# Reordering the attention, mixture, statistics and key-copy work within each pipeline step across the Activation, Vector and Tensor engines

A Trainium2 kernel in raw Bass, reviewed for correctness before it was run.

## The reference

~~~python
import numpy as np
import jax
import jax.numpy as jnp
def _softmax(x, axis=-1):
    return jax.nn.softmax(x, axis=axis)
def _gelu(x):
    return jax.nn.gelu(x, approximate=True)
def _silu(x):
    return jax.nn.silu(x)
def _sigmoid(x):
    return jax.nn.sigmoid(x)
def _layernorm(x, axis=-1, eps=1e-05):
    m = jnp.mean(x, axis=axis, keepdims=True)
    v = jnp.var(x, axis=axis, keepdims=True)
    return (x - m) / jnp.sqrt(v + eps)
def _scatter_add(tgt, idx, src, axis=0):
    return tgt.at[idx].add(src)
def _segment_sum(src, seg, n):
    return jax.ops.segment_sum(src, seg, n)
kernel_name = 'mk_flamingo_gated_d1_seqx_r2_539c44'
def setup_inputs(seed: int=0):
    np.random.seed(seed)
    _w = jnp.asarray
    def _rec_inputs():
        import jax
        import jax.numpy as jnp
        _rk = jax.random.key(seed)
        x = 7.22e-05 + 1 * jax.random.normal(jax.random.fold_in(_rk, 1), (16, 256, 2048), jnp.float32)
        _lenS = 256 - jax.random.randint(jax.random.fold_in(_rk, 7), (16,), 0, max(1, 256 // 4) + 1, jnp.int32)
        _lenS2 = 256 - jax.random.randint(jax.random.fold_in(_rk, 8), (16,), 0, max(1, 256 // 4) + 1, jnp.int32)
        _ctx_4096P = jax.random.normal(jax.random.fold_in(_rk, 11), (16, 16, 2048), jnp.float32)
        _ctx_4096c = jax.random.dirichlet(jax.random.fold_in(_rk, 511), 0.3 * jnp.ones((16,), jnp.float32), (16, 256))
        _ctx_4096t = jnp.einsum('bsk,bkd->bsd', _ctx_4096c, _ctx_4096P)
        _ctx_4096t = _ctx_4096t * jax.lax.rsqrt(jnp.mean(jnp.square(_ctx_4096t)) + 1e-12) * 0.953939
        ctx_4096 = 4.13588e-05 + 0.999923 * (_ctx_4096t + 0.3 * jax.random.normal(jax.random.fold_in(_rk, 611), (16, 256, 2048), jnp.float32))
        _g = jax.random.normal(jax.random.fold_in(_rk, 9001), (2, 1), jnp.float32)
        _g = jnp.sign(_g) * jnp.maximum(jnp.abs(_g), 1.0) + (_g == 0) * 1.0
        g_xattn = _g[0]
        g_ffn = _g[1]
        return (x, ctx_4096, g_xattn, g_ffn)
    x, ctx_4096, g_xattn, g_ffn = _rec_inputs()
    def _L0_xattn_setup():
        import jax, jax.numpy as jnp
        import numpy as np
        HEADS = 8
        WINDOW = 16
        def _pointwise(W, b, t):
            return jnp.einsum('oc,bct->bot', W, t) + b[None, :, None]
        key = jax.random.key(seed)
        ks = jax.random.split(key, 10)
        B, C, T = (4, 256, 2048)
        s = 0.02
        return {'x': jax.random.normal(ks[0], (B, C, T), jnp.float32), 'cond': jax.random.normal(ks[1], (B, C, T), jnp.float32), 'Wq': jax.random.normal(ks[2], (C, C), jnp.float32) * s, 'bq': jnp.zeros((C,), jnp.float32), 'Wk': jax.random.normal(ks[3], (C, C), jnp.float32) * s, 'bk': jnp.zeros((C,), jnp.float32), 'Wv': jax.random.normal(ks[4], (C, C), jnp.float32) * s, 'bv': jnp.zeros((C,), jnp.float32), 'Wo': jax.random.normal(ks[5], (C, C), jnp.float32) * s, 'bo': jnp.zeros((C,), jnp.float32)}
    _L0_xattn_all = _L0_xattn_setup()
    _L0_xattn_in = {k: v for k, v in _L0_xattn_all.items() if k in ('Wq', 'bq', 'Wk', 'bk', 'Wv', 'bv', 'Wo', 'bo')}
    del _L0_xattn_all
    def _L0_ffn_setup():
        import jax, jax.numpy as jnp
        import numpy as np
        K_TOP = 8
        key = jax.random.key(seed)
        k1, k2, k3 = jax.random.split(key, 3)
        B, S, H, E = (4, 2048, 2048, 64)
        hidden_states = jax.random.normal(k1, (B, S, H), dtype=jnp.float32)
        router_weight = jax.random.normal(k2, (E, H), dtype=jnp.float32)
        router_bias = jnp.zeros((E,), dtype=jnp.float32)
        expert_bias = jax.random.normal(k3, (E, H), dtype=jnp.float32) * 0.1
        return {'hidden_states': hidden_states, 'router_weight': router_weight, 'router_bias': router_bias, 'expert_bias': expert_bias}
    _L0_ffn_all = _L0_ffn_setup()
    _L0_ffn_in = {k: v for k, v in _L0_ffn_all.items() if k in ('router_weight', 'router_bias', 'expert_bias')}
    del _L0_ffn_all
    return {'x': x, 'ctx_4096': ctx_4096, 'g_xattn': g_xattn, 'g_ffn': g_ffn, 'L0_xattn_Wq': _L0_xattn_in['Wq'], 'L0_xattn_bq': _L0_xattn_in['bq'], 'L0_xattn_Wk': _L0_xattn_in['Wk'], 'L0_xattn_bk': _L0_xattn_in['bk'], 'L0_xattn_Wv': _L0_xattn_in['Wv'], 'L0_xattn_bv': _L0_xattn_in['bv'], 'L0_xattn_Wo': _L0_xattn_in['Wo'], 'L0_xattn_bo': _L0_xattn_in['bo'], 'L0_ffn_router_weight': _L0_ffn_in['router_weight'], 'L0_ffn_router_bias': _L0_ffn_in['router_bias'], 'L0_ffn_expert_bias': _L0_ffn_in['expert_bias']}
def reference(x, ctx_4096, g_xattn, g_ffn, L0_xattn_Wq, L0_xattn_bq, L0_xattn_Wk, L0_xattn_bk, L0_xattn_Wv, L0_xattn_bv, L0_xattn_Wo, L0_xattn_bo, L0_ffn_router_weight, L0_ffn_router_bias, L0_ffn_expert_bias):
    import jax
    import jax.numpy as jnp
    def _L0_xattn_ref(x, cond, Wq, bq, Wk, bk, Wv, bv, Wo, bo):
        import jax, jax.numpy as jnp
        import numpy as np
        HEADS = 8
        WINDOW = 16
        def _pointwise(W, b, t):
            return jnp.einsum('oc,bct->bot', W, t) + b[None, :, None]
        B, C, T = x.shape
        H, W = (HEADS, WINDOW)
        hd = C // H
        scale = hd ** (-0.5)
        pad_left = W // 2
        pad_right = W - pad_left - 1
        q = _pointwise(Wq, bq, x)
        k = _pointwise(Wk, bk, cond)
        v = _pointwise(Wv, bv, cond)
        k = jnp.pad(k, ((0, 0), (0, 0), (pad_left, pad_right)))
        v = jnp.pad(v, ((0, 0), (0, 0), (pad_left, pad_right)))
        idx = jnp.arange(T)[:, None] + jnp.arange(W)[None, :]
        k_win = k[:, :, idx].reshape(B, H, hd, T, W)
        v_win = v[:, :, idx].reshape(B, H, hd, T, W)
        qh = q.reshape(B, H, hd, T)
        dots = jnp.einsum('bhdt,bhdtw->bhtw', qh, k_win) * scale
        attn = jax.nn.softmax(dots, axis=-1)
        out = jnp.einsum('bhtw,bhdtw->bhdt', attn, v_win)
        out = out.reshape(B, C, T)
        return _pointwise(Wo, bo, out)
    def _L0_ffn_ref(hidden_states, router_weight, router_bias, expert_bias):
        import jax, jax.numpy as jnp
        import numpy as np
        K_TOP = 8
        B, S, H = hidden_states.shape
        E = router_weight.shape[0]
        T = B * S
        flat = hidden_states.reshape(T, H)
        logits = jnp.einsum('th,eh->te', flat, router_weight) + router_bias
        scores = jax.nn.softmax(logits, axis=-1)
        topk_w, topk_idx = jax.lax.top_k(scores, K_TOP)
        w_sum = topk_w.sum(axis=-1, keepdims=True)
        w_dense = jnp.zeros((T, E), dtype=scores.dtype).at[jnp.arange(T)[:, None], topk_idx].add(topk_w)
        bias_mix = jnp.einsum('te,eh->th', w_dense, expert_bias)
        out = flat * w_sum + bias_mix
        return out.reshape(B, S, H)
    x = x + jnp.tanh(g_xattn[0]) * _L0_xattn_ref(_layernorm(x, axis=-1), ctx_4096, L0_xattn_Wq, L0_xattn_bq, L0_xattn_Wk, L0_xattn_bk, L0_xattn_Wv, L0_xattn_bv, L0_xattn_Wo, L0_xattn_bo)
    x = x + jnp.tanh(g_ffn[0]) * _L0_ffn_ref(_layernorm(x, axis=-1), L0_ffn_router_weight, L0_ffn_router_bias, L0_ffn_expert_bias)
    return x
_drawn_inputs = setup_inputs
def setup_inputs(seed=0):
    import zlib
    import numpy as np
    out = dict(_drawn_inputs(seed))
    spreads = {'L0_xattn_bq': (0.0, 0.8),
     'L0_xattn_bk': (0.0, 0.8),
     'L0_xattn_bv': (0.0, 0.1),
     'L0_xattn_bo': (0.0, 0.1),
     'L0_ffn_router_bias': (0.0, 0.763)}
    factors = {'L0_xattn_Wq': 4.0, 'L0_xattn_Wk': 4.158}
    for name, (base, spread) in spreads.items():
        noise = np.random.default_rng([zlib.crc32(name.encode()), seed]).standard_normal(out[name].shape)
        drawn = base * np.exp(spread * noise) if base else spread * noise
        out[name] = jnp.asarray(drawn.astype(out[name].dtype))
    for name, factor in factors.items():
        out[name] = (out[name] * factor).astype(out[name].dtype)
    return out
~~~

## The kernel before

This version passed the check below.

Parts that the change does not touch are left out, as marked.

~~~python
from contextlib import ExitStack
import concourse.bass as bass
from concourse import mybir
F32 = mybir.dt.float32
F32R = mybir.dt.float32r
BF16 = mybir.dt.bfloat16
F16 = mybir.dt.float16
I32 = mybir.dt.int32
ALU = mybir.AluOpType
ACT = mybir.ActivationFunctionType
AX = mybir.AxisListType.X
P = 128
SUB = 32
HPG = 4
WINDOW = 16
LEFT = WINDOW // 2
KEYS = 48
CHUNK = 512
NB = CHUNK // SUB
HALF = NB // 2
UNITS = 4
EPS = 1e-5
NEG = -1e30
RSQRT_SEED = 0x5F3759DF
SCORE_SLOTS = 4
TOP = 2.0 ** 14
TINY = 1e-30
def gated_window_attention_and_router(nc, x, ctx, g_xattn, g_ffn, wqT, bq, wkT, bk, wvT, bv, woT, bo,
                                      wrT, rbias, experts, out):
    B, C, T = x.shape
    G = C // P
    NCH = T // CHUNK
    N = B * NCH
    E = wrT.shape[1]
    TB = CHUNK // P
    HD = C // 8
    SCALE = float(HD) ** -0.5
    assert HD == SUB and G == 2 and NCH == 4 and HPG * HD == P and B % 2 == 0
    with ExitStack() as stack:
        def sb(name, shape, dt=F32):
            return stack.enter_context(nc.sbuf_tensor(name, shape, dt))
        def bank(name):
            return stack.enter_context(nc.psum_tensor(name, [P, 512], F32))
        def sem(name):
            return stack.enter_context(nc.semaphore(name))
# ... lines 46 to 179 left out
        def live(b, c, off):
            return not isinstance(b, int) or 0 <= NCH * b + c + off < N
        def final(b, g, j):
            return (b + 1) * (NCH * G) + NCH * g + j + 1
        def finishing(b, c):
            if c == 3 and seq(b - 1):
                return 0, 1
            if c == 0 and seq(b - 2):
                return 1, 2
            return None
        def seq(b):
            return not isinstance(b, int) or 0 <= b < B
        def need(eng, s, value):
            if not isinstance(value, int) or value > 0:
                eng.wait_ge(s, value)
        def walk(eng, step):
# ... lines 196 to 208 left out
            step(B + 1, 0, 1 - B % 2)
        def place(c, off):
            return (c + off) % NCH, (c + off) // NCH
        def cols(ch):
            return slice(ch * CHUNK, (ch + 1) * CHUNK)
        def part(words, k):
            v = words.bitcast(F16)
            axes = " ".join(f"a{i}" for i in range(len(v.shape) - 1))
# ... lines 217 to 219 left out
        def _(sp):
            sp.dma_start(x_in[:, :, cols(0)], x[0, :, cols(0)].rearrange("(g p) t -> p g t", g=G)).then_inc(x_ld[0], 16)
            sp.dma_start(c_in[:], ctx[0, :, cols(0)].rearrange("(g p) t -> p g t", g=G)).then_inc(ctx_in, 16)
            for ch in range(1, NCH):
                sp.dma_start(x_in[:, :, cols(ch)],
                             x[0, :, cols(ch)].rearrange("(g p) t -> p g t", g=G)).then_inc(x_ld[ch], 16)
            sp.dma_start(wq_raw[:], wqT.rearrange("(g p) o -> p g o", g=G)).then_inc(w_ld, 16)
            for i, w in enumerate((wkT, wvT, woT)):
# ... lines 228 to 239 left out
            def step(b, c, par):
# ... lines 241 to 254 left out
                if live(b, c, 5) and live(b, c, 1):
                    ch, db = place(c, 5)
                    rows_in = address(x[b + db, :, cols(ch)].rearrange("(g p) t -> p g t", g=G))
                    need(sp, xl_rdy, done(1, b, c, 1, 0))
                    sp.dma_start(x_in[:, :, cols(ch)], rows_in).then_inc(x_ld[ch], 16)
            walk(sp, step)
            for g in range(G):
# ... lines 262 to 264 left out
        def _(pool):
# ... lines 266 to 285 left out
            pool.memset(q_diag[:], 0.0).then_inc(zeros, 1)
            pool.memset(v_diag[:], 0.0).then_inc(zeros, 1)
            pool.memset(prob[:], 0.0).then_inc(zeros, 1)
            pool.wait_ge(zeros, 5)
            pool.memset(ex[E:E + 1, :], 1.0).then_inc(consts, 1)
            pool.wait_ge(consts, 15)
            NEWTON = 15
            def inverse_root(chain, base, mv, rs, neg_mean, ready):
                k = [0]
                def link(ins):
                    k[0] += 1
                    ins.then_inc(chain, 1)
                    pool.wait_ge(chain, base + k[0])
                    pool.tensor_tensor(pool_pad[:], ident[:, 0:1], ident[:, 0:1], ALU.mult)
# ... lines 300 to 308 left out
                assert k[0] == NEWTON
                pool.tensor_scalar(neg_mean[:], mv[:, :, 0], -1.0, None, ALU.mult).then_inc(ready, 1)
            def ln1(b):
                need(pool, aggr1, (b + 1) * (G + 1))
# ... lines 313 to 315 left out
            def step(b, c, par):
                if c == 3 and seq(b + 1) and live(b, c, 0):
                    ln1(b + 1)
                def x_low():
                    ch, _ = place(c, 1)
                    need(pool, xh_rdy, done(1, b, c, 1, 0))
                    pool.tensor_tensor(x_lo[:], x_in[:, :, cols(ch)], x_hi[:], ALU.subtract).then_inc(xl_rdy, 1)
                if live(b, c, 1) and c < 3:
                    x_low()
                if live(b, c, 2):
                    need(pool, ch_rdy, done(1, b, c, 2, 0))
                    pool.tensor_tensor(c_lo[:], c_in[:], c_hi[:], ALU.subtract).then_inc(cl_rdy, 1)
                if live(b, c, 1) and c == 3:
                    x_low()
                def normalise(u):
                    need(pool, iv_rdy, done(UNITS, b, c, 0, u))
                    pool.tensor_tensor(score[:, u], score[:, u],
                                       p_inv[:, u, :].unsqueeze(2).to_broadcast([P, HALF, KEYS]),
                                       ALU.mult).then_inc(pm_rdy, 1)
                def low(u):
                    need(pool, ph_rdy, done(UNITS, b, c, 0, u))
                    pool.tensor_tensor(part(prob[:, u % 2], 1)[:, :, 0:KEYS], score[:, u],
                                       part(prob[:, u % 2], 0)[:, :, 0:KEYS], ALU.subtract).then_inc(pl_rdy, 1)
                if live(b, c, 0):
                    normalise(0)
# ... lines 341 to 346 left out
                    low(3)
                if c == 0 and seq(b - 1):
                    need(pool, aggr2, b * (G + 1))
                    pool.tensor_tensor(pool_pad[:], ident[:, 0:1], ident[:, 0:1], ALU.mult)
                    inverse_root(root2, (b - 1) * NEWTON, mv_x1, rs_x1, neg_mean_x1, ln2_rdy)
            walk(pool, step)
        @block.scalar
        def _(act):
            act.wait_ge(w_ld, 16 * 13)
            act.activation(gate_a[:], gates[:, 0:1], ACT.Tanh).then_inc(gate_rdy, 1)
            act.activation(gate_f[:], gates[:, 1:2], ACT.Tanh).then_inc(gate_rdy, 1)
            act.wait_ge(gate_rdy, 3)
            for i, k in enumerate("kvo"):
                act.activation(w_hi[k][:], x1[1][:, :, i * C:(i + 1) * C], ACT.Copy,
                               ).then_inc(w_high, 1)
            act.wait_ge(zeros, 5)
            def step(b, c, par):
                def spread_queries(g):
                    need(act, q_mm, done(2, b, c, 0, g))
                    need(act, s_mm, done(UNITS, b, c, -1, UNITS - 1))
                    for h in range(HPG):
                        r = slice(SUB * h, SUB * (h + 1))
                        act.activation(q_diag[r, g, :, r], ps_s[g][r, :].rearrange("p (n i) -> p n i", i=SUB),
                                       ACT.Identity, bias=bias["q"][r, g:g + 1]).then_inc(q_rdy, 1)
                if live(b, c, 0):
                    spread_queries(0)
                if live(b, c, -1):
                    for g in range(G):
                        need(act, av_mm, done(2, b, c, -1, g))
                        need(act, o_mm, done(2, b, c, -2, 1))
                        need(act, al_rdy, done(2, b, c, -2, g))
                        act.activation(att_hi[:, g], ps_a[g][:], ACT.Copy,
                                       scale=v_unscale[:, (c - 1) % 2, g:g + 1]).then_inc(ah_rdy, 1)
                if live(b, c, 0):
                    for g in range(G):
                        if g == 0:
                            need(act, vs_rdy, done(3, b, c, 0, 2))
                        act.activation(part(v_pair[:, g], 0), values[:, g, c * CHUNK:(c + 1) * CHUNK + SUB],
                                       ACT.Copy, scale=v_scale[:, g:g + 1]).then_inc(vh_rdy, 1)
                if live(b, c, 0):
                    spread_queries(1)
                def centre():
                    ch, db = place(c, 1)
                    need(act, x_ld[ch], (b + db + 1) * 16)
                    need(act, ln1_rdy, b + db + 1)
                    for g in range(G):
                        act.activation(x_in[:, g, cols(ch)], x_in[:, g, cols(ch)], ACT.Identity,
                                       bias=neg_mean_in[:, g:g + 1]).then_inc(xc_rdy, 1)
                def x_high():
                    ch, _ = place(c, 1)
                    need(act, xc_rdy, done(2, b, c, 1, 1))
                    need(act, q_mm, done(2, b, c, 0, 1))
                    act.activation(x_hi[:], x_in[:, :, cols(ch)], ACT.Copy).then_inc(xh_rdy, 1)
                if live(b, c, 1) and c < 3:
                    centre()
                if live(b, c, 1) and c < 3:
                    x_high()
                if live(b, c, 2):
                    need(act, ctx_in, done(1, b, c, 2, 0) * 16)
                    need(act, k_mm, done(2, b, c, 1, 1))
                    need(act, cl_rdy, done(1, b, c, 1, 0))
                    act.activation(c_hi[:], c_in[:], ACT.Copy).then_inc(ch_rdy, 1)
                if live(b, c, 1) and c == 3:
                    centre()
                    x_high()
                def exponent(u):
                    need(act, sh_rdy, done(UNITS, b, c, 0, u))
                    act.activation(score[:, u], score[:, u], ACT.Exp, scale=SCALE).then_inc(e_rdy, 1)
                def high(u):
                    need(act, pm_rdy, done(UNITS, b, c, 0, u))
                    need(act, pt_rdy, done(UNITS, b, c, 0, u - 2))
                    act.activation(part(prob[:, u % 2], 0)[:, :, 0:KEYS], score[:, u], ACT.Copy).then_inc(ph_rdy, 1)
                if live(b, c, 0):
                    exponent(0)
                    exponent(1)
                if c == 2 and seq(b - 1):
                    need(act, wt_mm, b)
                    act.activation(wd_t[:], ps_t[0:E + 1, 0:G * P].rearrange("e (g p) -> e g p", g=G),
                                   ACT.Copy).then_inc(wt_rdy, 1)
                def copy_rows(g):
                    need(act, t_mm, done(2, b, c, -1, g))
                    need(act, r_mm, done(1, b, c, -2, 0))
                    act.activation(x1_t[:, g], ps_t[:].rearrange("p (k t) -> p k t", k=TB), ACT.Copy).then_inc(xt_rdy, 1)
                ch, _ = place(c, 2)
                at = slice(LEFT + ch * CHUNK, LEFT + (ch + 1) * CHUNK)
                def copy_values(g):
                    need(act, v_mm, done(2, b, c, 2, g))
                    need(act, vl_rdy, done(2, b, c, -1, 1))
                    act.activation(values[:, g, at], ps_j[g][:], ACT.Identity,
                                   bias=bias["v"][:, g:g + 1]).then_inc(v_rdy, 1)
                def copy_keys(g):
                    need(act, k_mm, done(2, b, c, 2, g))
                    need(act, s_mm, done(UNITS, b, c, -1, UNITS - 1))
                    act.activation(keys[:, g, at], ps_j[g][:], ACT.Identity,
                                   bias=bias["k"][:, g:g + 1]).then_inc(k_rdy, 1)
                if live(b, c, 0):
                    exponent(2)
# ... lines 444 to 451 left out
                if live(b, c, 2):
                    copy_values(1)
                if c == 1 and seq(b - 1):
                    need(act, lg_rdy, b * G)
                    for g in range(G):
                        for j in range(2):
                            act.activation(lg[:, g, j], lg[:, g, j], ACT.Exp, bias=neg_top[:, g:g + 1],
                                           accum_out=z_all[:, g, j:j + 1]).then_inc(le_rdy, 1)
                if c == 3 and seq(b + 1):
                    need(act, ln1_rdy, b + 2)
                    need(act, q_mm, done(2, b, c, 0, 1))
                    for g in range(G):
                        act.activation(w_hi["q"][:, g], wq_raw[:, g], ACT.Copy, scale=rs_in[:, g:g + 1]).then_inc(wqh_rdy, 1)
                if live(b, c, -1):
                    copy_rows(1)
                if live(b, c, 0):
                    high(2)
                if live(b, c, 2):
                    copy_keys(0)
                if live(b, c, 0):
                    high(3)
                if live(b, c, 2):
                    copy_keys(1)
            walk(act, step)
        @block.vector
        def _(dve):
            dve.wait_ge(gate_rdy, 2)
            dve.wait_ge(w_ld, 16 * 13)
            wo_staged = x1[1][:, :, 2 * C:3 * C]
            dve.tensor_scalar(wo_staged, wo_staged, gate_a[:], None, ALU.mult).then_inc(gate_rdy, 1)
            dve.tensor_scalar(bias["o"][:], bias["o"][:], gate_a[:], None, ALU.mult).then_inc(sum_rdy, 1)
            for i, k in enumerate("kvo"):
                dve.wait_ge(w_high, i + 1)
                dve.tensor_tensor(w_lo[k][:], x1[1][:, :, i * C:(i + 1) * C], w_hi[k][:], ALU.subtract).then_inc(w_low, 1)
            dve.wait_ge(sum_mm, 1)
            dve.tensor_copy(wr_sum[:], ps_r[:, 0:E]).then_inc(sum_rdy, 1)
            dve.memset(pad[:, 3:4], 0.0).then_inc(fin_rdy, NCH * G)
            for g in range(G):
                dve.memset(pad[:, 4 + g:5 + g], 0.0).then_inc(out_st[g], 16)
            dve.wait_ge(sum_rdy, 2)
            dve.wait_ge(zeros, 5)
            def stats_in(ch):
                for g in range(G):
                    dve.bn_stats(st_in[:, g, ch], x_in[:, g, cols(ch)]).then_inc(st1_rdy, 1)
            def aggregate_in(b):
                need(dve, st1_rdy, b * (NCH * G) + NCH * G)
                dve.memset(pad[:, 1:2], 0.0).then_inc(aggr1, 1)
                for g in range(G):
                    dve.bn_aggr(mv_in[:, g], st_in[:, g]).then_inc(aggr1, 1)
            for ch in range(NCH):
                dve.wait_ge(x_ld[ch], 16)
                stats_in(ch)
            aggregate_in(0)
            ROUTER = 12
            def step(b, c, par):
                def spread(g):
                    need(dve, vh_rdy, done(2, b, c, 0, g))
                    dve.scalar_tensor_tensor(part(v_pair[:, g], 1), values[:, g, c * CHUNK:(c + 1) * CHUNK + SUB],
                                             v_scale[:, g:g + 1], part(v_pair[:, g], 0),
                                             ALU.mult, ALU.subtract).then_inc(vl_rdy, 1)
                    need(dve, vl_rdy, done(2, b, c, 0, g))
                    need(dve, av_mm, done(2, b, c, -1, g))
                    for h in range(HPG):
                        r = slice(SUB * h, SUB * (h + 1))
                        dve.transpose(v_diag[r, g, :, r],
                                      v_pair[r, g].rearrange("p (n i) -> p n i", i=SUB)).then_inc(vd_rdy, 1)
                def shift(u):
                    s = ps_s[u % 2][:, 0:HALF * KEYS].rearrange("p (n k) -> p n k", k=KEYS)
                    need(dve, s_mm, done(UNITS, b, c, 0, u))
                    dve.tensor_reduce(neg_max[:, u], s, AX, ALU.max, negate=True).then_inc(mx_rdy, 1)
                    need(dve, mx_rdy, done(UNITS, b, c, 0, u))
                    need(dve, pl_rdy, done(UNITS, b, c, 0, u - SCORE_SLOTS))
                    dve.tensor_tensor(score[:, u], s, neg_max[:, u, :].unsqueeze(2).to_broadcast([P, HALF, KEYS]),
                                      ALU.add).then_inc(sh_rdy, 1)
                def invert(u):
                    need(dve, e_rdy, done(UNITS, b, c, 0, u))
                    dve.tensor_reduce(p_sum[:, u], score[:, u], AX, ALU.add).then_inc(su_rdy, 1)
                    need(dve, su_rdy, done(UNITS, b, c, 0, u))
                    dve.reciprocal(p_inv[:, u], p_sum[:, u]).then_inc(iv_rdy, 1)
                def turn(u):
                    need(dve, pl_rdy, done(UNITS, b, c, 0, u))
                    need(dve, av_mm, done(2, b, c, -1, u // 2))
                    dve.transpose(prob_t[:, u // 2, (u % 2) * CHUNK:(u % 2 + 1) * CHUNK],
                                  prob[:, u % 2].rearrange("p n k -> p (n k)")).then_inc(pt_rdy, 1)
                def residual(g):
                    ch, db = place(c, -1)
                    buf = x1[(par if db == 0 else 1 - par)]
                    need(dve, o_mm, done(2, b, c, -1, g))
                    need(dve, res_in, done(1, b, c, -1, 0) * 16)
                    if ch == 0:
                        need(dve, out_st[g], b * 16)
                    dve.scalar_tensor_tensor(buf[:, g, cols(ch)], ps_j[g][:], bias["o"][:, g:g + 1], x_res[:, g],
                                             ALU.add, ALU.add).then_inc(x1_rdy, 1)
                def stats_x1(g):
                    ch, db = place(c, -1)
                    buf = x1[(par if db == 0 else 1 - par)]
                    need(dve, x1_rdy, done(2, b, c, -1, g))
                    dve.bn_stats(st_x1[:, g, ch], buf[:, g, cols(ch)]).then_inc(st2_rdy, 1)
                def finish(g, back, j):
                    buf = x1[par if back == 2 else 1 - par]
                    need(dve, mix_mm, (b - back) * (NCH * G) + NCH * g + j + 1)
                    dve.scalar_tensor_tensor(buf[:, g, cols(j)], buf[:, g, cols(j)], row_a[:, g:g + 1],
                                             ps_j[j % 2][:], ALU.mult, ALU.add).then_inc(fin_rdy, 1)
                if live(b, c, -1):
                    for g in range(G):
                        need(dve, ah_rdy, done(2, b, c, -1, g))
                        dve.scalar_tensor_tensor(att_lo[:, g], ps_a[g][:], v_unscale[:, (c - 1) % 2, g:g + 1],
                                                 att_hi[:, g], ALU.mult, ALU.subtract).then_inc(al_rdy, 1)
                if finishing(b, c):
                    for j in (2, 3):
                        finish(*finishing(b, c), j)
                if live(b, c, 0):
                    shift(0)
                    spread(0)
                if live(b, c, -1):
                    residual(0)
                if live(b, c, 0):
                    shift(1)
                if live(b, c, -1):
                    residual(1)
                    stats_x1(0)
                    stats_x1(1)
                if c == 0 and seq(b - 1):
                    need(dve, st2_rdy, b * (NCH * G))
                    dve.memset(pad[:, 2:3], 0.0).then_inc(aggr2, 1)
                    for g in range(G):
                        dve.bn_aggr(mv_x1[:, g], st_x1[:, g]).then_inc(aggr2, 1)
                if live(b, c, 0):
                    invert(0)
                    shift(2)
                    invert(1)
                if c == 1 and seq(b - 1):
                    router_logits(b)
                if live(b, c, 0):
                    shift(3)
                    invert(2)
                    invert(3)
                    spread(1)
                    turn(0)
                    turn(1)
                if c == 3 and seq(b + 1):
                    need(dve, wqh_rdy, (b + 2) * G)
                    for g in range(G):
                        dve.scalar_tensor_tensor(w_lo["q"][:, g], wq_raw[:, g], rs_in[:, g:g + 1], w_hi["q"][:, g],
                                                 ALU.mult, ALU.subtract).then_inc(wql_rdy, 1)
                if live(b, c, 2):
                    ch, _ = place(c, 2)
                    need(dve, v_rdy, done(2, b, c, 2, 1))
                    dve.tensor_reduce(v_max[:, :, ch], values[:, :, LEFT + ch * CHUNK:LEFT + (ch + 1) * CHUNK],
                                      AX, ALU.max, apply_absolute_value=True).then_inc(vm_rdy, 1)
                if live(b, c, 1):
                    ch, _ = place(c, 1)
                    first, last = max(ch - 1, 0), min(ch + 1, NCH - 1)
                    slot = v_unscale[:, ch % 2]
                    need(dve, vm_rdy, done(1, b, c, 2 if live(b, c, 2) else 1, 0))
                    dve.tensor_reduce(v_top[:], v_max[:, :, first:last + 1], AX, ALU.max).then_inc(vs_rdy, 1)
                    need(dve, vs_rdy, done(3, b, c, 1, 0))
                    dve.tensor_scalar(slot, v_top[:], TINY, 1.0 / TOP, ALU.max, ALU.mult).then_inc(vs_rdy, 1)
                    need(dve, vs_rdy, done(3, b, c, 1, 1))
                    dve.reciprocal(v_scale[:], slot).then_inc(vs_rdy, 1)
                if c == 1 and seq(b - 1):
                    router_weights(b)
                if live(b, c, 0):
                    turn(2)
                    turn(3)
                if live(b, c, 5) and live(b, c, 1):
                    ch, db = place(c, 5)
                    need(dve, x_ld[ch], (b + db + 1) * 16)
                    stats_in(ch)
                    if ch == NCH - 1:
                        aggregate_in(b + db)
                if c >= 2 and seq(b - 1):
                    for j in (0, 1):
                        finish(c - 2, 1, j)
            def router_logits(b):
                base = (b - 1) * ROUTER
                need(dve, r_mm, (b - 1) * NCH + NCH)
                need(dve, ln2_rdy, b)
                for g in range(G):
                    dve.scalar_tensor_tensor(wd[:, g, 0:E], wr_sum[:], neg_mean_x1[:, g:g + 1], ps_r[:, g * E:(g + 1) * E],
                                             ALU.mult, ALU.add).then_inc(small, 1)
                dve.wait_ge(small, base + 2)
                for g in range(G):
                    dve.scalar_tensor_tensor(lg[:, g, 0], wd[:, g, 0:E], rs_x1[:, g:g + 1], rb[:],
                                             ALU.mult, ALU.add).then_inc(small, 1)
                dve.wait_ge(small, base + 4)
                dve.memset(pad[:, 0:1], 0.0).then_inc(small, 1)
                for g in range(G):
                    dve.max(top[:, g], lg[:, g, 0]).then_inc(small, 1)
                dve.wait_ge(small, base + 7)
                dve.tensor_scalar(neg_top[:], top[:, :, 0], -1.0, None, ALU.mult).then_inc(small, 1)
                dve.match_replace(lg[:, 0, 1], top[:, 0], lg[:, 0, 0], NEG).then_inc(lg_rdy, 1)
                dve.match_replace(lg[:, 1, 1], top[:, 1], lg[:, 1, 0], NEG).then_inc(lg_rdy, 1)
            def router_weights(b):
# ... lines 646 to 648 left out
                dve.reciprocal(z_inv[:], z_all[:, :, 0]).then_inc(small, 1)
                dve.tensor_tensor(wd[:, :, 0:E], lg[:, :, 0], lg[:, :, 1], ALU.subtract).then_inc(small, 1)
                dve.wait_ge(small, base + 10)
                dve.tensor_scalar(z_inv[:], z_inv[:], gate_f[:], None, ALU.mult).then_inc(small, 1)
                dve.wait_ge(small, base + 11)
                dve.tensor_tensor(wd[:, :, 0:E], wd[:, :, 0:E], z_inv[:].unsqueeze(2).to_broadcast([P, G, E]),
                                  ALU.mult).then_inc(small, 1)
                dve.wait_ge(small, base + 12)
                dve.tensor_reduce(w_sum[:], wd[:, :, 0:E], AX, ALU.add).then_inc(wsum_rdy, 1)
                need(dve, wsum_rdy, 3 * b - 2)
                dve.tensor_tensor(w_sum[:], w_sum[:], rs_x1[:], ALU.mult).then_inc(wsum_rdy, 1)
                need(dve, wsum_rdy, 3 * b - 1)
                dve.tensor_scalar(row_a[:], w_sum[:], 1.0, None, ALU.add).then_inc(wsum_rdy, 1)
                dve.tensor_tensor(wd[:, :, E:E + 1].rearrange("p g o -> p (g o)"), w_sum[:], neg_mean_x1[:],
                                  ALU.mult).then_inc(wd_rdy, 1)
            walk(dve, step)
        @block.tensor
        def _(pe):
            pe.wait_ge(w_ld, 16 * 13)
            pe.wait_ge(consts, 15)
            for i in range(T // P):
                ins = pe.matmul(ps_r[:, 0:E], ones, wr[:, i], start=(i == 0), stop=(i == T // P - 1))
            ins.then_inc(sum_mm, 1)
            pe.wait_ge(w_low, 3)
            def project(dst, k, g, hi, lo):
                o = slice(g * P, (g + 1) * P)
                terms = [(w_hi[k], hi), (w_lo[k], hi), (w_hi[k], lo)]
                n = 0
                for w, v in terms:
                    for i in range(G):
                        ins = pe.matmul(dst[:], w[:, i, o], v[:, i], start=(n == 0), stop=(n == 2 * G + 1))
                        n += 1
                return ins
            def step(b, c, par):
                def mixture(g, back, j):
                    need(pe, wt_rdy, b - back + 1)
                    if j < 2 and live(b, c, 2):
                        need(pe, k_rdy, done(2, b, c, 2, j))
                    elif j < 2 and live(b, c, -1):
                        need(pe, x1_rdy, done(2, b, c, -1, j))
                    else:
                        need(pe, fin_rdy, final(b - back, g, j - 2))
                    pe.matmul(ps_j[j % 2][:], wd_t[:, g], ex[:, cols(j)], start=True, stop=True).then_inc(mix_mm, 1)
                if live(b, c, 0):
                    for g in range(G):
                        need(pe, xl_rdy, done(1, b, c, 0, 0))
                        need(pe, wql_rdy, (b + 1) * G)
                        need(pe, sh_rdy, done(UNITS, b, c, -1, 2 + g))
                        project(ps_s[g], "q", g, x_hi, x_lo).then_inc(q_mm, 1)
                if live(b, c, -1):
                    for g in range(G):
                        need(pe, pt_rdy, done(UNITS, b, c, -1, 2 * g + 1))
                        need(pe, vd_rdy, done(8, b, c, -1, 4 * g + 3))
                        need(pe, al_rdy, done(2, b, c, -2, g))
                        for j in range(NB + 1):
                            lo = max(0, (2 * j - 1) * SUB)
                            hi = min(2 * NB * SUB, (2 * j + 1) * SUB)
                            q0 = max(0, (j - 1) * SUB)
                            q1 = min(CHUNK, (j + 1) * SUB)
                            for n, (kv, kp) in enumerate(((0, 0), (1, 0), (0, 1))):
                                ins = pe.matmul(ps_a[g][:, q0:q1], part(v_diag[:, g, j], kv),
                                                part(prob_t[:, g, lo:hi], kp),
                                                start=(j == 0 and n == 0), stop=(j == NB), skip_group_check=True)
                        ins.then_inc(av_mm, 1)
                if finishing(b, c):
                    for j in (2, 3):
                        mixture(*finishing(b, c), j)
                def scores(u):
                    g, half = u // 2, u % 2
                    if u < 2:
                        need(pe, q_rdy, done(8, b, c, 0, 4 * u + 3))
                    else:
                        need(pe, sh_rdy, done(UNITS, b, c, 0, u - 2))
                    s = ps_s[u % 2]
                    pe.matmul(s[:, 0:HALF * KEYS], ident_b[:], mask[:].rearrange("p n k -> p (n k)"),
                              start=True, stop=False)
                    for n in range(HALF):
                        tb = half * HALF + n
                        at = c * CHUNK + tb * SUB
                        ins = pe.matmul(s[:, n * KEYS:(n + 1) * KEYS], q_diag[:, g, tb], keys[:, g, at:at + KEYS],
                                        start=False, stop=(n == HALF - 1))
                    ins.then_inc(s_mm, 1)
                if live(b, c, 0):
                    need(pe, k_rdy, done(2, b, c, 1 if live(b, c, 1) else 0, 1))
                    scores(0)
                if live(b, c, -1):
                    for g in range(G):
                        if g == 0:
                            need(pe, al_rdy, done(2, b, c, -1, 1))
                        if live(b, c, 1):
                            need(pe, k_rdy, done(2, b, c, 1, g))
                        if c == 3 and seq(b - 1):
                            need(pe, fin_rdy, final(b - 1, 0, 2 + g))
                        if c == 0 and seq(b - 2):
                            need(pe, fin_rdy, final(b - 2, 1, 2 + g))
                        project(ps_j[g], "o", g, att_hi, att_lo).then_inc(o_mm, 1)
                if live(b, c, 0):
                    scores(1)
                if c == 2 and seq(b - 1):
                    need(pe, wd_rdy, b)
                    need(pe, xt_rdy, done(2, b, c, -2, 1) if live(b, c, -2) else 2 * N)
                    for g in range(G):
                        ins = pe.transpose(ps_t[0:E + 1, g * P:(g + 1) * P], wd[:, g], ident[:])
                    ins.then_inc(wt_mm, 1)
                def rows(g):
                    ch, db = place(c, -1)
                    buf = x1[(par if db == 0 else 1 - par)]
                    need(pe, x1_rdy, done(2, b, c, -1, g))
                    need(pe, xt_rdy, done(2, b, c, -1, g - 1))
                    if c == 2 and seq(b - 1):
                        need(pe, wt_rdy, b)
                    for k in range(TB):
                        t = ch * CHUNK + k * P
                        ins = pe.transpose(ps_t[:, k * P:(k + 1) * P], buf[:, g, t:t + P], ident[:])
                    ins.then_inc(t_mm, 1)
                if live(b, c, 0):
                    scores(2)
# ... lines 766 to 769 left out
                if live(b, c, 2):
                    for g in range(G):
                        need(pe, cl_rdy, done(1, b, c, 2, 0))
                        if live(b, c, -1):
                            need(pe, x1_rdy, done(2, b, c, -1, g))
                        else:
                            need(pe, k_rdy, done(2, b, c, 1, g))
                        project(ps_j[g], "v", g, c_hi, c_lo).then_inc(v_mm, 1)
                if live(b, c, -1):
# ... lines 779 to 783 left out
                if live(b, c, -1):
                    ch, db = place(c, -1)
                    need(pe, xt_rdy, done(2, b, c, -1, 1))
                    if ch == 0:
                        need(pe, lg_rdy, b * G)
                        if isinstance(b, int) and b == 0:
                            need(pe, sum_rdy, 2)
                    for k in range(TB):
                        for g in range(G):
                            ins = pe.matmul(ps_r[:, g * E:(g + 1) * E], x1_t[:, g, k], wr[:, ch * TB + k],
                                            start=(ch == 0 and k == 0 and g == 0),
                                            stop=(ch == NCH - 1 and k == TB - 1), skip_group_check=True)
                    ins.then_inc(r_mm, 1)
                if c >= 2 and seq(b - 1):
                    for j in (0, 1):
                        mixture(c - 2, 1, j)
            walk(pe, step)
def kernel(**inputs):
    import numpy as np
    import concourse.bacc as bacc
    from concourse import mybir as _mybir
    from concourse.bass_utils import run_bass_kernel_spmd as run
    a = {k: np.asarray(v) for k, v in inputs.items()}
    col = lambda v: np.ascontiguousarray(v.reshape(2, 128).T)
    arrays = {
        "x_dram": a["x"], "ctx_dram": a["ctx_4096"], "g_xattn_dram": a["g_xattn"], "g_ffn_dram": a["g_ffn"],
        "wqT_dram": a["L0_xattn_Wq"].T, "bq_dram": col(a["L0_xattn_bq"]),
        "wkT_dram": a["L0_xattn_Wk"].T, "bk_dram": col(a["L0_xattn_bk"]),
# ... lines 812 to 818 left out
    args = [nc.dram_tensor(k, v.shape, _mybir.dt.from_np(v.dtype), kind="ExternalInput").ap() for k, v in arrays.items()]
    args.append(nc.dram_tensor("out_dram", a["x"].shape, _mybir.dt.float32, kind="ExternalOutput").ap())
# ... lines 821 to 824 left out
~~~

## The change

The change shortens the critical path of each pipeline step. The attention product, its evacuation and its low-part subtraction are split per head group, so that the first half's `scores(0)` and `shift(0)` run between the two attention halves. The router mixtures for columns 0 and 1 move from the end of one step to the start of the next, beside columns 2 and 3. The layer-norm statistics of the incoming chunk move from the end of a step (five chunks ahead) to the middle of the next step (four ahead). Each key copy is issued earlier, `copy_keys(0)` before `high(2)` and `copy_keys(1)` before `high(3)`, and `turn(0)` and `turn(1)` run before `spread(1)`.

~~~diff
--- before.py
+++ after.py
@@ -360,8 +360,14 @@
                 act.activation(w_hi[k][:], x1[1][:, :, i * C:(i + 1) * C], ACT.Copy,
                                ).then_inc(w_high, 1)
             act.wait_ge(zeros, 5)
             def step(b, c, par):
+                def attention_high(g):
+                    need(act, av_mm, done(2, b, c, -1, g))
+                    need(act, o_mm, done(2, b, c, -2, 1))
+                    need(act, al_rdy, done(2, b, c, -2, g))
+                    act.activation(att_hi[:, g], ps_a[g][:], ACT.Copy,
+                                   scale=v_unscale[:, (c - 1) % 2, g:g + 1]).then_inc(ah_rdy, 1)
                 def spread_queries(g):
                     need(act, q_mm, done(2, b, c, 0, g))
                     need(act, s_mm, done(UNITS, b, c, -1, UNITS - 1))
                     for h in range(HPG):
@@ -370,20 +376,17 @@
                                        ACT.Identity, bias=bias["q"][r, g:g + 1]).then_inc(q_rdy, 1)
                 if live(b, c, 0):
                     spread_queries(0)
                 if live(b, c, -1):
-                    for g in range(G):
-                        need(act, av_mm, done(2, b, c, -1, g))
-                        need(act, o_mm, done(2, b, c, -2, 1))
-                        need(act, al_rdy, done(2, b, c, -2, g))
-                        act.activation(att_hi[:, g], ps_a[g][:], ACT.Copy,
-                                       scale=v_unscale[:, (c - 1) % 2, g:g + 1]).then_inc(ah_rdy, 1)
+                    attention_high(0)
                 if live(b, c, 0):
                     for g in range(G):
                         if g == 0:
                             need(act, vs_rdy, done(3, b, c, 0, 2))
                         act.activation(part(v_pair[:, g], 0), values[:, g, c * CHUNK:(c + 1) * CHUNK + SUB],
                                        ACT.Copy, scale=v_scale[:, g:g + 1]).then_inc(vh_rdy, 1)
+                if live(b, c, -1):
+                    attention_high(1)
                 if live(b, c, 0):
                     spread_queries(1)
                 def centre():
                     ch, db = place(c, 1)
@@ -463,16 +466,16 @@
                     for g in range(G):
                         act.activation(w_hi["q"][:, g], wq_raw[:, g], ACT.Copy, scale=rs_in[:, g:g + 1]).then_inc(wqh_rdy, 1)
                 if live(b, c, -1):
                     copy_rows(1)
+                if live(b, c, 2):
+                    copy_keys(0)
                 if live(b, c, 0):
                     high(2)
                 if live(b, c, 2):
-                    copy_keys(0)
+                    copy_keys(1)
                 if live(b, c, 0):
                     high(3)
-                if live(b, c, 2):
-                    copy_keys(1)
             walk(act, step)
         @block.vector
         def _(dve):
             dve.wait_ge(gate_rdy, 2)
@@ -503,8 +506,12 @@
                 stats_in(ch)
             aggregate_in(0)
             ROUTER = 12
             def step(b, c, par):
+                def attention_low(g):
+                    need(dve, ah_rdy, done(2, b, c, -1, g))
+                    dve.scalar_tensor_tensor(att_lo[:, g], ps_a[g][:], v_unscale[:, (c - 1) % 2, g:g + 1],
+                                             att_hi[:, g], ALU.mult, ALU.subtract).then_inc(al_rdy, 1)
                 def spread(g):
                     need(dve, vh_rdy, done(2, b, c, 0, g))
                     dve.scalar_tensor_tensor(part(v_pair[:, g], 1), values[:, g, c * CHUNK:(c + 1) * CHUNK + SUB],
                                              v_scale[:, g:g + 1], part(v_pair[:, g], 0),
@@ -552,17 +559,26 @@
                     need(dve, mix_mm, (b - back) * (NCH * G) + NCH * g + j + 1)
                     dve.scalar_tensor_tensor(buf[:, g, cols(j)], buf[:, g, cols(j)], row_a[:, g:g + 1],
                                              ps_j[j % 2][:], ALU.mult, ALU.add).then_inc(fin_rdy, 1)
                 if live(b, c, -1):
-                    for g in range(G):
-                        need(dve, ah_rdy, done(2, b, c, -1, g))
-                        dve.scalar_tensor_tensor(att_lo[:, g], ps_a[g][:], v_unscale[:, (c - 1) % 2, g:g + 1],
-                                                 att_hi[:, g], ALU.mult, ALU.subtract).then_inc(al_rdy, 1)
+                    attention_low(0)
+                if finishing(b, c):
+                    for j in (0, 1):
+                        finish(*finishing(b, c), j)
+                if live(b, c, 0):
+                    shift(0)
+                if live(b, c, 4) and live(b, c, 0):
+                    ch, db = place(c, 4)
+                    need(dve, x_ld[ch], (b + db + 1) * 16)
+                    stats_in(ch)
+                    if c == 3:
+                        aggregate_in(b + 1)
+                if live(b, c, -1):
+                    attention_low(1)
                 if finishing(b, c):
                     for j in (2, 3):
                         finish(*finishing(b, c), j)
                 if live(b, c, 0):
-                    shift(0)
                     spread(0)
                 if live(b, c, -1):
                     residual(0)
                 if live(b, c, 0):
@@ -585,11 +601,11 @@
                 if live(b, c, 0):
                     shift(3)
                     invert(2)
                     invert(3)
-                    spread(1)
                     turn(0)
                     turn(1)
+                    spread(1)
                 if c == 3 and seq(b + 1):
                     need(dve, wqh_rdy, (b + 2) * G)
                     for g in range(G):
                         dve.scalar_tensor_tensor(w_lo["q"][:, g], wq_raw[:, g], rs_in[:, g:g + 1], w_hi["q"][:, g],
@@ -613,17 +629,8 @@
                     router_weights(b)
                 if live(b, c, 0):
                     turn(2)
                     turn(3)
-                if live(b, c, 5) and live(b, c, 1):
-                    ch, db = place(c, 5)
-                    need(dve, x_ld[ch], (b + db + 1) * 16)
-                    stats_in(ch)
-                    if ch == NCH - 1:
-                        aggregate_in(b + db)
-                if c >= 2 and seq(b - 1):
-                    for j in (0, 1):
-                        finish(c - 2, 1, j)
             def router_logits(b):
                 base = (b - 1) * ROUTER
                 need(dve, r_mm, (b - 1) * NCH + NCH)
                 need(dve, ln2_rdy, b)
@@ -681,12 +688,15 @@
                 return ins
             def step(b, c, par):
                 def mixture(g, back, j):
                     need(pe, wt_rdy, b - back + 1)
-                    if j < 2 and live(b, c, 2):
-                        need(pe, k_rdy, done(2, b, c, 2, j))
-                    elif j < 2 and live(b, c, -1):
-                        need(pe, x1_rdy, done(2, b, c, -1, j))
+                    if j < 2 and live(b, c, 1):
+                        need(pe, k_rdy, done(2, b, c, 1, j))
+                    elif j < 2 and live(b, c, -2):
+                        need(pe, x1_rdy, done(2, b, c, -2, j))
+                    elif j < 2:
+                        need(pe, x1_rdy, 2 * N)
+                        need(pe, fin_rdy, final(B - 1, g - 1, 2 + j))
                     else:
                         need(pe, fin_rdy, final(b - back, g, j - 2))
                     pe.matmul(ps_j[j % 2][:], wd_t[:, g], ex[:, cols(j)], start=True, stop=True).then_inc(mix_mm, 1)
                 if live(b, c, 0):
@@ -694,26 +704,8 @@
                         need(pe, xl_rdy, done(1, b, c, 0, 0))
                         need(pe, wql_rdy, (b + 1) * G)
                         need(pe, sh_rdy, done(UNITS, b, c, -1, 2 + g))
                         project(ps_s[g], "q", g, x_hi, x_lo).then_inc(q_mm, 1)
-                if live(b, c, -1):
-                    for g in range(G):
-                        need(pe, pt_rdy, done(UNITS, b, c, -1, 2 * g + 1))
-                        need(pe, vd_rdy, done(8, b, c, -1, 4 * g + 3))
-                        need(pe, al_rdy, done(2, b, c, -2, g))
-                        for j in range(NB + 1):
-                            lo = max(0, (2 * j - 1) * SUB)
-                            hi = min(2 * NB * SUB, (2 * j + 1) * SUB)
-                            q0 = max(0, (j - 1) * SUB)
-                            q1 = min(CHUNK, (j + 1) * SUB)
-                            for n, (kv, kp) in enumerate(((0, 0), (1, 0), (0, 1))):
-                                ins = pe.matmul(ps_a[g][:, q0:q1], part(v_diag[:, g, j], kv),
-                                                part(prob_t[:, g, lo:hi], kp),
-                                                start=(j == 0 and n == 0), stop=(j == NB), skip_group_check=True)
-                        ins.then_inc(av_mm, 1)
-                if finishing(b, c):
-                    for j in (2, 3):
-                        mixture(*finishing(b, c), j)
                 def scores(u):
                     g, half = u // 2, u % 2
                     if u < 2:
                         need(pe, q_rdy, done(8, b, c, 0, 4 * u + 3))
@@ -727,11 +719,35 @@
                         at = c * CHUNK + tb * SUB
                         ins = pe.matmul(s[:, n * KEYS:(n + 1) * KEYS], q_diag[:, g, tb], keys[:, g, at:at + KEYS],
                                         start=False, stop=(n == HALF - 1))
                     ins.then_inc(s_mm, 1)
+                def attend(g):
+                    need(pe, pt_rdy, done(UNITS, b, c, -1, 2 * g + 1))
+                    need(pe, vd_rdy, done(8, b, c, -1, 4 * g + 3))
+                    need(pe, al_rdy, done(2, b, c, -2, g))
+                    for j in range(NB + 1):
+                        lo = max(0, (2 * j - 1) * SUB)
+                        hi = min(2 * NB * SUB, (2 * j + 1) * SUB)
+                        q0 = max(0, (j - 1) * SUB)
+                        q1 = min(CHUNK, (j + 1) * SUB)
+                        for n, (kv, kp) in enumerate(((0, 0), (1, 0), (0, 1))):
+                            ins = pe.matmul(ps_a[g][:, q0:q1], part(v_diag[:, g, j], kv),
+                                            part(prob_t[:, g, lo:hi], kp),
+                                            start=(j == 0 and n == 0), stop=(j == NB), skip_group_check=True)
+                    ins.then_inc(av_mm, 1)
+                if finishing(b, c):
+                    for j in (0, 1):
+                        mixture(*finishing(b, c), j)
+                if live(b, c, -1):
+                    attend(0)
                 if live(b, c, 0):
                     need(pe, k_rdy, done(2, b, c, 1 if live(b, c, 1) else 0, 1))
                     scores(0)
+                if live(b, c, -1):
+                    attend(1)
+                if finishing(b, c):
+                    for j in (2, 3):
+                        mixture(*finishing(b, c), j)
                 if live(b, c, -1):
                     for g in range(G):
                         if g == 0:
                             need(pe, al_rdy, done(2, b, c, -1, 1))
@@ -793,11 +809,8 @@
                             ins = pe.matmul(ps_r[:, g * E:(g + 1) * E], x1_t[:, g, k], wr[:, ch * TB + k],
                                             start=(ch == 0 and k == 0 and g == 0),
                                             stop=(ch == NCH - 1 and k == TB - 1), skip_group_check=True)
                     ins.then_inc(r_mm, 1)
-                if c >= 2 and seq(b - 1):
-                    for j in (0, 1):
-                        mixture(c - 2, 1, j)
             walk(pe, step)
 def kernel(**inputs):
     import numpy as np
     import concourse.bacc as bacc
~~~

## The check

The check is the build for the chip, then a run in the instruction-level simulator with its race detector on. The run must end, and the outputs must be finite and agree with the reference within bounds. The ways it can end:

A. it passes
B. a data race: two accesses to the same memory (SBUF, PSUM or DRAM) that nothing orders, a PSUM bank conflict among them
C. a semaphore race: a wait that different increments can meet, or an increment or clear that is not ordered with a wait and can change what the wait sees
D. deadlock or hang: instructions wait on each other for ever, whether the build finds the cycle, the simulator stops, or the run times out
E. NaN or inf turns up in an output or on the way
F. wrong values: finite, but they differ from the reference by more than the check allows
G. a read of memory that was never written or still holds another tile's data, or an access out of bounds
H. the build refuses the kernel: no space, an operand or instruction that the hardware rules do not allow, or a check of the builder such as low-precision accumulation
I. the chip stops the program with an error

## The review, before the run

Write s = 4b + c for the step; N = 64, B = 16. The bodies of `walk`, `done` and part of the SP step are not shown, so their form is inferred from their uses.

**`v_pair[:, 1]` reuse (least trusted).** Previously ACT waited for `av_mm` of both groups before either `v_pair` write. Those waits implied `vd_rdy`, so the old transposes were finished. Now only `attention_high(0)` comes first, which covers group 0. For group 1 the remaining order is `need(act, vs_rdy, done(3, b, c, 0, 2))`. That third increment comes from the `v_scale` reciprocal in DVE step s-1, issued after `spread(1)` of s-1 even in its new place. This relies on DVE finishing in program order. The passing version relies on the same thing: ACT reads `neg_top` after waiting only on `lg_rdy`, which later `match_replace` instructions raise. Closed.

**`v_scale`, `v_unscale`.** `spread(1)` still waits on `vh_rdy` before `v_scale` is rewritten. `attention_low(1)` waits on `ah_rdy` and precedes the write of the same-parity `v_unscale` slot. Safe.

**PSUM `ps_j`.** A mixture with j < 2 at step s follows the "k" projection of chunk s+1.
- The wait `done(2, b, c, 1, j)` is exactly `copy_keys(j)` of that chunk.
- At s = 63 and 64 no "k" projection ran in the step before. The last user was "o" of chunk s-2, and `x1_rdy` covers it.
- At s = 67, `final(15, -1, 2+j)` = 127+j, which equals `final(14, 1, 2+j)`; `x1_rdy` is 128.
- At s = 68 it is 131+j, the finish of (15, 0, 2+j).
- Columns 2 and 3 wait for the finishes of 0 and 1; "o" waits for those of 2 and 3.

The order of `mix_mm` and `fin_rdy` increments is unchanged: g0 j0..3, then g1 j0..3.

**`ps_a`, `ps_s`.** `attend(g)` waits on `al_rdy` of chunk s-2. `scores(0)` waits on `q_rdy` 4 and `scores(1)` on all 8. Counts of `av_mm`, `ah_rdy`, `al_rdy`, `vd_rdy` and `pt_rdy` still rise in group or unit order. No accumulation group is open across the interleaving.

**Statistics.** Prologue chunks 0..3, then steps 0..59, give chunks 4..63, each once. `place(c, 4)` is (c, 1), so the wait is `x_ld[c]` ≥ 16(b+2). SP issues that load in step s-1 after `xl_rdy` of chunk s. `aggregate_in(b + 1)` at c = 3 sees all 8(b+2) increments of `st1_rdy`. The slot cannot be centred or reloaded earlier, because `ln1_rdy` depends on this aggregate.

**Deadlock at c = 3.** Pool now starts the step blocked in `ln1(b+1)` until DVE aggregates.
- DVE first needs `attention_low(0)`, finishes 0 and 1, and `shift(0)`.
- These need ACT `spread_queries(0)` and `attention_high(0)`, and PE q projection, mixtures, `attend(0)` and `scores(0)`.
- None of them needs Pool's step 3: `xl_rdy` for this chunk and `pl_rdy` for s-1 come from Pool's step 2.
- ACT's `centre()` comes later and waits for Pool. The chain is acyclic.

SP's x load is the last item of its step. The old DVE already waited for it before finishing columns 0 and 1, so no SP item up to that load can depend on the moved finishes. `out_st[g]` is waited for at one 16 per batch, which points to one store per group after column 3; that finish stays in the same step.

**ACT tail and `turn` order.** `copy_keys` needs `k_mm` and the previous chunk's `s_mm`. The PE work shown before the "k" projection has no wait on `turn(2)` or `high(2)`. `turn(0)` and `turn(1)` need `high(0)` and `high(1)`, which do not depend on `spread(1)` of this step: `copy_values` waits on `vl_rdy` of s-1. Safe.

**`wd_t`, `row_a`, x1 buffers.** All finishes of a batch still end at (b+2, 0) in that batch's numbering, before `router_weights` at c = 1 and the `wd_t` copy at c = 2 rewrite their inputs.

**Numerics, shapes.** No operand, scale or dtype changed. Helper functions are defined before use. With a loop-register b, only branches built from expressions already in use are taken.

Chances: A 89%, B 4%, C 1%, D 3%, E 0.5%, F 1%, G 0.5%, H 0.5%, I 0.5%.

Forecast: A.

## The result

The version passed the check.

## An earlier try

An earlier version of this change failed with a data race:

~~~text
PsumBankConflict: PSUM bank conflict (core 0): DVE READ(ps_j0) and the earlier PE WRITE(ps_j0) both use PSUM bank 4, partitions 0-31, and nothing orders them: the earlier instruction is PE instruction #13101 and engine DVE is only synchronized with PE instructions through #13099. Two engines may not access one 2048-byte PSUM bank within the same 32-partition quadrant at the same time, reads included and whether or not their bytes overlap (here partitions 0-127 on PE and 0-127 on DVE): the bank is one single-ported RAM per partition and the hardware does not arbitrate. On trn2 the NEFF runs to completion and NRT reports TRAINIUM_NC_ERROR_TYPE_PSUM_COLLISION (NRT_EXEC_COMPLETED_WITH_ERR, code 1004), a colliding read can return corrupted data and a colliding Activation or DVE write is mostly dropped; measured for every pairing of a PE write, an Activation read or write and a DVE read or write in one block, clean across quadrants and across banks. Order the two with a semaphore wait, or put them on different banks. (neuron-cc's scheduler fences such pairs, in a pass concourse does not run; Tile serializes the accesses to each PSUM bank.)
[cut]
~~~

From that version to this one:

~~~diff
--- before.py
+++ after.py
@@ -689,18 +689,19 @@
             def step(b, c, par):
                 def mixture(g, back, j):
                     need(pe, wt_rdy, b - back + 1)
                     if j < 2 and live(b, c, 1):
                         need(pe, k_rdy, done(2, b, c, 1, j))
                     elif j < 2 and live(b, c, -2):
                         need(pe, x1_rdy, done(2, b, c, -2, j))
                     elif j < 2:
                         need(pe, x1_rdy, 2 * N)
+                        need(pe, fin_rdy, final(B - 1, g - 1, 2 + j))
                     else:
                         need(pe, fin_rdy, final(b - back, g, j - 2))
                     pe.matmul(ps_j[j % 2][:], wd_t[:, g], ex[:, cols(j)], start=True, stop=True).then_inc(mix_mm, 1)
                 if live(b, c, 0):
                     for g in range(G):
                         need(pe, xl_rdy, done(1, b, c, 0, 0))
                         need(pe, wql_rdy, (b + 1) * G)
                         need(pe, sh_rdy, done(UNITS, b, c, -1, 2 + g))
                         project(ps_s[g], "q", g, x_hi, x_lo).then_inc(q_mm, 1)
~~~

## Which parts matter

Each of these was run through the same check:

- the change without its part at lines 685 to 715 (from `if j < 2 and live(b, c, 2):`) of the kernel before: failed with a data race ("PsumBankConflict: PSUM bank conflict (core 0): PE WRITE(ps_a0) and the earlier Activation READ(ps_a0) both use PSUM bank 2, partitions 0-31, and nothing orders them: the earlier instruction is Activation instruction #51 and engine PE is only synchronized with Activation instructions through #46. Two engines may not access one 2048-byte PSUM bank within the same 32-partition quadrant at the same time, reads included and whether or not their bytes overlap (here partitions 0-127 on Activation and 0-127 on PE): the bank is one single-ported RAM per partition")
- the change without its part at lines 731 to 799 (from `if live(b, c, 0):`) of the kernel before: deadlocked ("DeadlockException: Deadlock detected! / simulate(): machine quiescent with 23 timeline(s) still parked — deadlock: /   core 0 I-1810: parked on SemWait { wait: SyncWait { sync_type: semaphore, id: 116, ant_name: Some("av_mm"), wait_mode: sem_ge_imm, wait_value: Some(1), wait_reg: None }, receive_overhead_ns: 8 }")

## Why

Write s = 4b + c for the step; B = 16 and N = 64. `walk` and `done` are partly left out, so their form is inferred from their uses.

**`ps_j` in the last two steps.** The earlier try decides this place. It lacked one wait and stopped on "DVE READ(ps_j0) and the earlier PE WRITE(ps_j0)". Batch 15 has its g = 0 mixtures at s = 67 and its g = 1 mixtures at s = 68, and no projection uses `ps_j` between them. At s = 68 neither `live(b, c, 1)` nor `live(b, c, -2)` holds, so, apart from the `wt_rdy` wait met at s = 66, that try waited only for `need(pe, x1_rdy, 2 * N)`, met since s = 64. The j = 0 mixture of g = 1 could overwrite `ps_j[0]` while DVE still read the j = 2 mixture of g = 0 there.

The passing version adds `need(pe, fin_rdy, final(B - 1, g - 1, 2 + j))`. For g = 1 this is 128 + 0 + 2 + j + 1 = 131 + j, which is the finish of (15, 0, 2 + j). For g = 0 it is 127 + j, equal to `final(14, 1, 2 + j)`. Those finishes were already ordered, because DVE issues them at s = 64 before the residuals that bring `x1_rdy` to 128. Only s = 68 was open.

**`ps_j` in the other steps.** The mixtures for columns 0 and 1 moved from the end of one step to the start of the next, so the offset in `need(pe, k_rdy, done(2, b, c, 1, j))` had to fall from 2 to 1. With 2 kept, PE would wait near the start of a step for a key copy whose projection it issues later in that same step. That would be a deadlock (not run). At s = 63 and 64 the last user is the "o" projection of chunk s - 2, covered by `need(pe, x1_rdy, done(2, b, c, -2, j))`.

**`ps_a` and the split attention product.** Each `attend(g)` raises `av_mm` once and waits for `al_rdy` of chunk s - 2. The runs with a part left out show that the removal and the insertion belong together. Without the first part the old attention block stays beside the new one, so the product is issued twice. The second write meets ACT's read: "PE WRITE(ps_a0) and the earlier Activation READ(ps_a0)". Without the second part there is no attention product, so no instruction raises `av_mm`, and a wait for value 1 parks for ever. These runs do not test the new mixture waits or the new interleaving.

**Statistics at c = 3.** Pool begins this step in `ln1(b + 1)`, waiting on `aggr1`. On DVE, `aggregate_in(b + 1)` now stands after `shift(0)` and before `turn(0)`. Nothing ahead of it needs Pool's step 3: `shift(0)` needs `pl_rdy` from step s - 1. Had the block stayed after the turns with offset 4, `turn(0)` would stand first on DVE, waiting for `low(0)`. On Pool, `low(0)` stands behind `ln1(b + 1)`, which waits for the aggregate behind `turn(0)`. That is a cycle (not run).

**`v_pair[:, 1]`.** ACT writes it before `attention_high(1)`, so `av_mm` no longer covers the transposes of group 1 from step s - 1. What remains is `need(act, vs_rdy, done(3, b, c, 0, 2))`, raised by the `v_scale` reciprocal that DVE issues after `spread(1)`. Moving `spread(1)` behind that reciprocal would have lost this order (not run).

**Not settled.** No run isolates the moves on ACT and DVE: the statistics, the key copies, the order of `turn` and `spread`, or the split evacuation. For them the evidence is the pass of the whole and the code.

## On a chip

The reuse of `v_pair` rests on the Vector engine finishing in program order, since the semaphore comes from a later instruction than the transposes; this is a reading of the code, and no chip run is shown. A PSUM order that the simulator had missed could, where two engines' accesses overlap in one bank and quadrant, by the Trainium skill's page "PSUM — Partial Sum Buffer", let the program end with status 1004 and possibly corrupted reads.

## The review in hindsight

The forecast was right. The deciding step was counting the drain steps apart from the steady state: "At s = 68 it is 131+j, the finish of (15, 0, 2+j)". That is the wait whose absence made the earlier try fail.

The review named `v_pair[:, 1]` as least trusted and gave the drain of `ps_j` three short bullets. It did not say that `x1_rdy` alone, already at 128, would leave s = 68 open, which is what makes the added wait necessary there and redundant at s = 67.

The deadlock walk for c = 3 put the aggregate before any DVE wait on Pool's own step, which is the property that matters.

## What to carry to other kernels

When work moves across a step boundary in a software pipeline, recount every wait offset and then trace the drain steps separately, because the projections that ordered bank reuse in the steady state no longer run there. A semaphore wait does not cover work that the raising engine issues after the increment waited for; ask which reads of the bank come before the new write and check that a wait covers each of them. A moved matmul group must be removed and inserted together: in the runs above, the doubled product gave a PSUM bank conflict and the missing one a deadlock.
